# A change to a kernel

A Trainium2 kernel in Tile for eight cores. Each change is traced through the code before it is run; then its result is given, and at the end why.

## The inputs

From the reference program:

~~~python
kernel_name = 'mk_adaln_d1_jaxref_r4_eddf33'
~~~

The reference program's inputs, by name, type and shape, before any split over the cores:

~~~text
L0_attn_x: bfloat16 [16, 1024, 256]
L0_attn_q_w: bfloat16 [256, 256]
L0_attn_q_b: bfloat16 [256]
L0_attn_k_w: bfloat16 [256, 256]
L0_attn_k_b: bfloat16 [256]
L0_attn_v_w: bfloat16 [256, 256]
L0_attn_v_b: bfloat16 [256]
L0_attn_o_w: bfloat16 [256, 256]
L0_attn_o_b: bfloat16 [256]
L0_ffn_w_gate: bfloat16 [704, 256]
L0_ffn_w_up: bfloat16 [704, 256]
L0_ffn_w_down: bfloat16 [256, 704]
L0_c: bfloat16 [16, 256]
L0_wmod: bfloat16 [256, 1536]
~~~

## The kernel

This version passes the check below. Parts that the changes do not touch are left out, as marked.

~~~python
import numpy as np
import concourse.bass as bass
import concourse.tile as tile
from concourse import mybir
from contextlib import ExitStack
F32 = mybir.dt.float32
BF = mybir.dt.bfloat16
F16 = mybir.dt.float16
I32 = mybir.dt.int32
I16 = mybir.dt.int16
ACT = mybir.ActivationFunctionType
OP = mybir.AluOpType
X = mybir.AxisListType.X
D, H, HD, S, I = 256, 16, 16, 1024, 704
CR = 63
def input_shard_spec():
    ax = ("core_a", "core_b", "hbm")
    return {
        "L0_attn_x": (ax, None, None),
        "L0_c": (ax, None),
        "L0_ffn_w_gate": (ax, None),
        "L0_ffn_w_up": (ax, None),
        "L0_ffn_w_down": (ax, None),
    }
def _consts(nc):
# ... lines 26 to 28 left out
    hi = ali.astype(np.float16)
    lo = (ali - hi.astype(np.float32)).astype(np.float16)
# ... lines 31 to 41 left out
    B = -60000.0
    msk = np.stack([np.where(f > p, B, 0.0), np.where(f > p + 64, B, 0.0),
                    np.where(p > f, B, 0.0), np.where(p + 64 > f, B, 0.0)], 1)
    msk = np.concatenate([msk, msk], 0).astype(np.float16)
    i64 = np.concatenate([np.eye(64), np.eye(64)], 0).astype(np.float16)
# ... lines 47 to 49 left out
    c["msk"] = nc.inline_tensor(msk, name="c_msk")
    c["i64"] = nc.inline_tensor(i64, name="c_i64")
# ... lines 52 to 56 left out
    def __init__(self):
        self.t = {"PE": 0.0, "ACT": 0.0, "DVE": 0.0, "POOL": 0.0}
        self.ready = {}
        self.cur = "main"
    def add(self, eng, cost, lat):
        t0 = max(self.t[eng], self.ready.get(self.cur, 0.0))
        self.t[eng] = t0 + cost
        self.ready[self.cur] = t0 + cost + lat
def _n(ap):
    n = 1
    for d in ap.shape[1:]:
        n *= d
    return n
class _Eng:
    def __init__(self, eng, plan, key):
        self._e, self._p, self._k = eng, plan, key
    def __getattr__(self, name):
# ... lines 74 to 77 left out
        def call(*a, **kw):
# ... lines 79 to 86 left out
            elif k == "DVE":
# ... lines 88 to 95 left out
                elif out.dtype == F16:
                    c = n * 0.0007 + 0.06
                else:
                    c = n * 0.00104 + 0.07
                p.add(k, c, 0.08)
            else:
                c = n * 0.0011 + 0.25 if name == "tensor_scalar" else n * 0.0021 + 0.1
                p.add(k, c, 0.15)
            return f(*a, **kw)
        return call
def kernel(tc, ins, outs):
    nc = tc.nc
    plan = _Plan()
    V, G, A, PE = (_Eng(e, plan, k) for e, k in ((nc.vector, "DVE"), (nc.gpsimd, "POOL"), (nc.scalar, "ACT"), (nc.tensor, "PE")))
    SP = nc.sync
# ... lines 111 to 113 left out
    with ExitStack() as es:
        cp = es.enter_context(tc.sbuf_pool(name="const", bufs=1))
        bp = es.enter_context(tc.sbuf_pool(name="batch", bufs=2))
        wp = es.enter_context(tc.sbuf_pool(name="work", bufs=2))
        pp = es.enter_context(tc.sbuf_pool(name="pexp", bufs=6))
        stp = es.enter_context(tc.psum_pool(name="st", bufs=3))
        op = es.enter_context(tc.psum_pool(name="acc", bufs=1))
        xp = es.enter_context(tc.psum_pool(name="mxp", bufs=1))
        mp = es.enter_context(tc.psum_pool(name="misc", bufs=2))
        def ps(shape, dt=F32):
            return mp.tile(shape, dt, name="mps", tag="mps")
        cs = cp.tile([2, D], BF, name="cs")
        SP.dma_start(cs[:], c_in[:, :])
        xs = []
        for b in range(2):
            xt = cp.tile([128, 8, D], BF, name=f"xt{b}")
            xs.append(xt)
        def load_x(b, q):
            SP.dma_start(xs[b][:, 4 * q:4 * q + 4, :], x_in[b, 512 * q:512 * q + 512, :].rearrange("(t p) f -> p t f", p=128))
        load_x(0, 0)
        wm = cp.tile([128, 2, 6 * D], BF, name="wm")
        A.dma_start(wm[:], ins["L0_wmod"].rearrange("(k p) f -> p k f", p=128))
        id32 = cp.tile([128, 128], F32, name="id32")
        id16 = cp.tile([128, 128], F16, name="id16")
        nid16 = cp.tile([128, 128], F16, name="nid16")
        msk = cp.tile([128, 4, 128], F16, name="msk")
        i64 = cp.tile([128, 64], F16, name="i64")
        A.dma_start(id32[:], consts["id32"][:, :])
        SP.dma_start(id16[:], consts["id16"][:, :])
        wns = {}
        for nm in ("k", "q", "v", "o"):
            wn = wp.tile([128, 2, D], BF, name="wn", bufs=2)
            (A if nm in "qk" else SP).dma_start(wn[:], ins[f"L0_attn_{nm}_w"].rearrange("(k p) f -> p k f", p=128))
            wns[nm] = wn
        bcol = cp.tile([128, 3, 2], BF, name="bcol")
        for i, nm in enumerate(("q", "k", "v")):
            SP.dma_start(bcol[:, i, :], ins[f"L0_attn_{nm}_b"].rearrange("(k p) -> p k", p=128))
        SP.dma_start(nid16[:], consts["nid16"][:, :])
        SP.dma_start(msk[:], consts["msk"][:, :, :])
        SP.dma_start(i64[:], consts["i64"][:, :])
        idb = cp.tile([128, 128], BF, name="idb")
        V.tensor_copy(idb[:], id16[:])
        zero = cp.tile([128, 136], F16, name="zero")
        V.memset(zero[:], 0.0)
        QA, KA, VA = {}, {}, {}
        def alloc_attn(b, c):
            qa = bp.tile([128, 8, 512], F16, name="QA", bufs=2)
            ka = bp.tile([128, 8, 512], F16, name="KA", bufs=3)
            va = bp.tile([128, 4, H, HD + 1], F16, name="VA", bufs=4)
            for j in range(2):
                SP.dma_start(qa[64 * j + 48:64 * j + 64, :, :], consts["qaug"][j, :, :, :])
                SP.dma_start(ka[64 * j + 48:64 * j + 64, :, :], consts["kaug"][c, j, :, :, :])
            G.memset(va[:, :, :, HD:HD + 1], 1.0)
            QA[b, c], KA[b, c], VA[b, c] = qa, ka, va
        ct = cp.tile([2, D], F32, name="ct")
        A.activation(ct[:], cs[:], ACT.Tanh, scale=0.5)
        V.scalar_tensor_tensor(ct[:], ct[:], 1.0, cs[:], op0=OP.add, op1=OP.mult)
        c2 = ct
        V.tensor_scalar(c2[:], ct[:], 128.0, None, op0=OP.mult)
        sT = cp.tile([128, 2, 2], F32, name="sT")
        p0 = ps([128, 2, 2])
        for k in range(2):
            PE.transpose(p0[:, k, :], c2[:, 128 * k:128 * k + 128], id32[0:2, 0:2])
        V.tensor_copy(sT[:], p0[:])
        sH = cp.tile([128, 2, 2], F16, name="sH")
        sL = cp.tile([128, 2, 2], F16, name="sL")
        V.tensor_copy(sH[:], sT[:])
        V.tensor_sub(sL[:], sT[:], sH[:])
        modT = cp.tile([128, 4, 2], F32, name="modT")
# ... lines 183 to 190 left out
        ones = cp.tile([128, 128], F16, name="ones")
        V.memset(ones[:], 1.0)
        wT = {}
        def load_wT(nm):
            t = cp.tile([128, 2, D], BF, name=f"w{nm}T")
            p0 = ps([128, 2, D], BF)
            for k in range(2):
                for m in range(2):
                    PE.transpose(p0[:, k, 128 * m:128 * m + 128], wns[nm][:, m, 128 * k:128 * k + 128], idb[:])
            if nm == "q":
                A.activation(t[:], p0[:], ACT.Copy, scale=0.25)
            else:
                A.activation(t[:], p0[:], ACT.Copy)
            wT[nm] = t
        for nm in ("k", "q", "v"):
            load_wT(nm)
        bc32 = cp.tile([128, 3, 2], F32, name="bc32")
        V.tensor_copy(bc32[:], bcol[:])
        V.tensor_scalar(bc32[:, 0, :], bcol[:, 0, :], 0.25, None, op0=OP.mult)
        def ln_acc(mv, tiles, a, e):
            for i in range(a, e):
                st6 = wp.tile([128, 6], F32, name="st6", bufs=4)
                V.bn_stats(st6[:], tiles[i])
                V.bn_aggr(mv[:, i, :], st6[:])
        def ln_fin(mv, nt):
            v = wp.tile([128, 4], F32, name="lnv")
            y = wp.tile([128, 4], F32, name="lny")
            a = wp.tile([128, 4], F32, name="lna")
            nb = wp.tile([128, 4], F32, name="lnb")
            V.tensor_scalar(v[:, :nt], mv[:, :nt, 1], 1e-5, None, op0=OP.add)
            V.tensor_scalar(y[:, :nt].bitcast(I32), v[:, :nt].bitcast(I32), 1, None, op0=OP.logical_shift_right)
            V.tensor_scalar(y[:, :nt].bitcast(I32), y[:, :nt].bitcast(I32), -1.0, float(0x5F3759DF), op0=OP.mult, op1=OP.add)
            for _ in range(3):
# ... lines 224 to 226 left out
            V.scalar_tensor_tensor(nb[:, :nt], mv[:, :nt, 0], -1.0, y[:, :nt], op0=OP.mult, op1=OP.mult)
            return y, nb
        qk_ready = set()
        used = [0]
        pend1, pend2 = [], []
        freed = []
        def acq(k=0):
            while True:
                for t in [t for t in freed if t <= plan.t["PE"]]:
                    freed.remove(t)
                    used[0] -= 1
                if used[0] < (1 if pend1 else 2):
                    break
                yield
            used[0] += 1
        def rel(k=0):
            freed.append(plan.ready[plan.cur])
        def qkv(b, hf):
            sc = nc.dram_tensor(f"sc{b}{hf}", [2, 2, 256, 512], F16)
            tl = [xs[b][:, 4 * hf + t, :] for t in range(4)]
            mv = wp.tile([128, 4, 2], F32, name="mv", bufs=4)
            ln_acc(mv, tl, 0, 2)
# ... lines 249 to 252 left out
            hH = bp.tile([128, 2, 512], F16, name="hH")
            hL = bp.tile([128, 2, 512], F16, name="hL", bufs=1)
            nh = [wp.tile([128, 2, D], F32, name="hx", bufs=4) for _ in range(2)]
            for t in range(4):
                G.tensor_scalar(nh[t // 2][:, t % 2, :], tl[t], r[:, t:t + 1], nb[:, t:t + 1], op0=OP.mult, op1=OP.add)
            yield
            yield
            for k in range(2):
                yield from acq()
                p0 = ps([128, 512])
                for t in range(4):
                    PE.transpose(p0[:, 128 * t:128 * t + 128], nh[t // 2][:, t % 2, 128 * k:128 * k + 128], id32[:])
                yield
                h32 = wp.tile([128, 512], F32, name="h32")
                A.activation(hH[:, k, :], p0[:], ACT.Identity, bias=modT[:, k, b:b + 1], scale=modT[:, 2 + k, b:b + 1])
                A.activation(h32[:], p0[:], ACT.Identity, bias=modT[:, k, b:b + 1], scale=modT[:, 2 + k, b:b + 1])
                rel()
                G.tensor_sub(hL[:, k, :], h32[:], hH[:, k, :])
                yield
            alloc_attn(b, hf)
            for nm, dst, i in (("k", KA[b, hf], 1), ("q", QA[b, hf], 0)):
                for m in range(2):
                    hi = wp.tile([128, 512], F16, name="hi", bufs=3)
                    lo = wp.tile([128, 512], F16, name="lo", bufs=3)
                    yield from acq()
                    p0 = ps([128, 512])
                    nn = 0
                    for s_ in (hH, hL):
                        for k in range(2):
# ... lines 282 to 284 left out
                    bias = bc32[:, i, m:m + 1]
                    A.activation(hi[:], p0[:], ACT.Identity, bias=bias)
                    if (b, hf) == (0, 0):
                        V.scalar_tensor_tensor(lo[:], p0[:], bias, hi[:], op0=OP.add, op1=OP.subtract)
                    else:
                        f32 = wp.tile([128, 512], F32, name="h32")
                        A.activation(f32[:], p0[:], ACT.Identity, bias=bias)
                        G.tensor_sub(lo[:], f32[:], hi[:])
                    rel()
                    SP.dma_start(sc[i, 0, 128 * m:128 * m + 128, :], hi[:])
                    SP.dma_start(sc[i, 1, 128 * m:128 * m + 128, :], lo[:])
                    yield
                for s_, w in enumerate((0, 1, 0) if nm == "k" else (0, 0, 1)):
                    for j in range(2):
                        (A if (b, hf) == (0, 0) and j else SP).dma_start(dst[64 * j + 16 * s_:64 * j + 16 * s_ + 16, :, :],
                                     sc[i, w, :, :].rearrange("(g j d) c -> j d g c", j=2, d=16)[j])
            for t2 in range(2):
                yield from acq()
                p0 = ps([128, 2, D])
                for t in range(2):
                    for k in range(2):
                        o = 128 * (2 * t2 + t)
                        PE.matmul(p0[:, t, :], lhsT=hH[:, k, o:o + 128], rhs=wT["v"][:, k, :], start=k == 0, stop=k == 1)
                yield
                A.activation(VA[b, hf][:, 2 * t2:2 * t2 + 2, :, 0:HD], p0[:].rearrange("p t (h d) -> p t h d", d=HD), ACT.Copy)
                rel()
                yield
            qk_ready.add((b, hf))
        def max_ops(b, c, g):
            qa = QA[b, c]
            W = c + 1
            mx = wp.tile([128, 2, 4, W], F32, name=f"mx{c}", bufs=4)
            out_ = []
            def op(t, cc):
                nk = 512 if cc < c else 128 * (t + 1)
                last = cc == c
                px = xp.tile([128, 2, 512], F32, name="xps")
                for j in range(2):
                    o = 64 * j
                    PE.matmul(px[:, j, :nk], lhsT=qa[o:o + CR, g, 128 * t:128 * t + 128], rhs=KA[b, cc][o:o + CR, g, 0:nk],
                              start=True, stop=not last, tile_position=(o, 0), skip_group_check=True)
                if last:
                    for u in range(2):
                        for j in range(2):
                            o = 64 * j
                            PE.matmul(px[:, j, nk - 128 + 64 * u:nk - 64 + 64 * u], lhsT=msk[o:o + 64, 2 + u, :], rhs=i64[o:o + 64, :],
                                      start=False, stop=u == 1, tile_position=(o, 0), skip_group_check=True)
                V.tensor_reduce(mx[:, :, t, cc], px[:, :, :nk], axis=X, op=OP.max)
            def fin0():
                m16 = wp.tile([128, 8], F16, name="m16", bufs=6)
                if W == 1:
                    V.tensor_copy(m16[:], mx[:].rearrange("p j t w -> p (j t w)"))
                else:
                    V.tensor_tensor(m16[:].rearrange("p (j t) -> p j t", j=2), mx[:, :, :, 0], mx[:, :, :, 1], op=OP.max)
                return m16
            def fin1(m16):
                pT = ps([8, 128])
                PE.matmul(pT[:], lhsT=m16[:], rhs=nid16[:], start=True, stop=True)
                return pT
            def fin2(pT):
                mT = wp.tile([8, 128], F16, name="mT")
                V.tensor_copy(mT[:], pT[:])
                for j in range(2):
                    SP.dma_start(qa[64 * j + CR:64 * j + CR + 1, g, :], mT[4 * j:4 * j + 4, :])
            return [(op, t, cc) for t in range(4) for cc in range(W)], fin0, fin1, fin2
        def stage_max(b, c, gg):
            qa = QA[b, c]
            W = c + 1
            mx = wp.tile([128, 2, 2, 4, W], F32, name=f"mx{c}")
            for g2 in range(2):
                g = 2 * gg + g2
                for t in range(4):
                    for cc in range(W):
                        nk = 512 if cc < c else 128 * (t + 1)
                        for j in range(2):
                            o = 64 * j
                            p0 = xp.tile([128, 512], F32, name="xps")
                            last = cc == c
                            PE.matmul(p0[:, :nk], lhsT=qa[o:o + CR, g, 128 * t:128 * t + 128], rhs=KA[b, cc][o:o + CR, g, 0:nk],
                                      start=True, stop=not last, tile_position=(o, 0), skip_group_check=True)
                            if last:
                                for u in range(2):
                                    PE.matmul(p0[:, nk - 128 + 64 * u:nk - 64 + 64 * u], lhsT=msk[o:o + 64, 2 + u, :], rhs=i64[o:o + 64, :],
                                              start=False, stop=u == 1, tile_position=(o, 0), skip_group_check=True)
                            V.tensor_reduce(mx[:, j, g2, t, cc:cc + 1], p0[:, :nk], axis=X, op=OP.max)
            m16 = wp.tile([128, 16], F16, name="m16")
            if c == 0:
                V.tensor_copy(m16[:], mx[:].rearrange("p j g t w -> p (j g t w)"))
            else:
                V.tensor_tensor(m16[:].rearrange("p (j g t) -> p j g t", j=2, g=2), mx[:, :, :, :, 0], mx[:, :, :, :, 1], op=OP.max)
            pT = ps([16, 128])
            PE.matmul(pT[:], lhsT=m16[:], rhs=nid16[:], start=True, stop=True)
            mT = wp.tile([16, 128], F16, name="mT")
            V.tensor_copy(mT[:], pT[:])
            for j in range(2):
                SP.dma_start(qa[64 * j + CR:64 * j + CR + 1, 2 * gg:2 * gg + 2, :], mT[8 * j:8 * j + 8, :])
        Os, Ps, Abs = {}, {}, {}
        def qk_exp(b, c, g, kt):
            qa = QA[b, c]
            q0 = max(0, 128 * kt - 512 * c)
            n = 512 - q0
            ka = KA[b, kt // 4]
            kc = 128 * (kt % 4)
            sts = [stp.tile([128, 512], F32, name="sps") for j in range(2)]
            for j in range(2):
                o = 64 * j
                PE.matmul(sts[j][:, :n], lhsT=ka[o:o + 64, g, kc:kc + 128], rhs=qa[o:o + 64, g, q0:512],
                          start=True, stop=kt < 4 * c, tile_position=(o, 0), skip_group_check=True)
            if kt >= 4 * c:
                for u in range(2):
                    for j in range(2):
                        o = 64 * j
                        PE.matmul(sts[j][:, 64 * u:64 * u + 64], lhsT=msk[o:o + 64, u, :], rhs=i64[o:o + 64, :], start=False,
                                  stop=u == 1, tile_position=(o, 0), skip_group_check=True)
            pj = []
            for j in range(2):
                P = pp.tile([128, 512], BF, name="P")
                A.activation(P[:, :n], sts[j][:, :n], ACT.Exp)
                pj.append(P)
            Ps[b, c, g, kt] = pj
        def pv(b, c, g, kt):
            q0 = max(0, 128 * kt - 512 * c)
            if kt == 0:
                O = op.tile([128, 4, 2, HD + 1], F32, name="O")
                Os[b, c, g] = O
                PE.matmul(O[:].rearrange("p a b c -> p (a b c)"), lhsT=zero[:, 0:128], rhs=zero[:, 0:136], start=True, stop=False, skip_group_check=True)
            O = Os[b, c, g]
            pj = Ps.pop((b, c, g, kt))
            for j in range(2):
                for qt in range(q0 // 128, 4):
                    off = 128 * qt - q0
                    PE.matmul(O[:, qt, j, :], lhsT=pj[j][:, off:off + 128], rhs=VA[b, kt // 4][:, kt % 4, 2 * g + j, :],
                              start=False, stop=kt == 4 * c + qt, skip_group_check=True)
            if kt == 4 * c + 3:
                Ab = Abs[b, c]
                R = wp.tile([128, 4, 2], F32, name="R")
                V.reciprocal(R[:], O[:, :, :, HD])
                V.tensor_tensor(Ab[:, :, 32 * g:32 * g + 32].rearrange("p t (j d) -> p t j d", j=2), O[:, :, :, 0:HD],
                                R[:].unsqueeze(3).broadcast_to([128, 4, 2, HD]), op=OP.mult)
        C22 = float(2 ** 22)
        def quant32(src, dst, P, nb):
            mx = wp.tile([128, 32], F32, name="qmx", bufs=4)
            rs = wp.tile([128, 32], F32, name="qrs", bufs=4)
            V.tensor_reduce(mx[:P, :nb], src, axis=X, op=OP.max, apply_absolute_value=True)
            yield
            V.tensor_scalar(mx[:P, :nb], mx[:P, :nb], (1.0 + 2.0 ** -22) / 6.0, 1e-12, op0=OP.mult, op1=OP.max)
            yield
            V.reciprocal(rs[:P, :nb], mx[:P, :nb])
            y = wp.tile([128, 32, 16], F32, name="qy", bufs=4)
            m = wp.tile([128, 32, 16], F32, name="qm", bufs=4)
# ... lines 435 to 437 left out
            yield
            V.tensor_scalar(m[:P, :nb].bitcast(I32), y[:P, :nb].bitcast(I32), 0x7F800000, None, op0=OP.bitwise_and)
            yield
            V.tensor_scalar(m[:P, :nb], m[:P, :nb], 1.0, 1.5 * C22, op0=OP.max, op1=OP.mult)
            G.tensor_tensor(y[:P, :nb], y[:P, :nb], m[:P, :nb], op=OP.add)
            G.tensor_tensor(q[:P, :nb], y[:P, :nb], m[:P, :nb], op=OP.subtract)
# ... lines 444 to 447 left out
        def quant16(src, dst, nb):
            mx = wp.tile([128, 44], F32, name="hmx", bufs=4)
            rs = wp.tile([128, 44], F32, name="hrs", bufs=4)
# ... lines 451 to 455 left out
            y = wp.tile([128, 44, 16], F16, name="hy", bufs=4)
            m = wp.tile([128, 44, 16], F16, name="hm", bufs=4)
# ... lines 458 to 470 left out
        NW = 2 * 88 * 2 + 6 * 32
        wall = cp.tile([128, 8, NW], F16, name="wall")
        def ffn_weights():
            wmine = cp.tile([128, NW], F16, name="wmine")
            G.memset(wmine[:], 0.0)
            for i, nm in enumerate(("gate", "up")):
                wn = wp.tile([88, D], BF, name="fwn")
                SP.dma_start(wn[:], ins[f"L0_ffn_w_{nm}"][:, :])
                wq = wp.tile([88, D], F16, name="fwq")
# ... lines 480 to 488 left out
            wn = wp.tile([32, I], BF, name="fwn2", bufs=1)
            SP.dma_start(wn[:], ins["L0_ffn_w_down"][:, :])
            wq = wp.tile([32, I], F16, name="fwq2", bufs=1)
# ... lines 492 to 496 left out
            for k in range(6):
                P = 128 if k < 5 else 64
# ... lines 499 to 516 left out
        def w_gu(i, k, q):
            return wall[:, 2 * q:2 * q + 2, 176 * i + 88 * k:176 * i + 88 * k + 88]
        rowmod, woG, boG = {}, [], []
        def rowmods():
            sHB = wp.tile([128, 2, 2, 128], F16, name="xq", bufs=4)
            sLB = wp.tile([128, 2, 2, 128], F16, name="xq", bufs=4)
            sH32 = cp.tile([128, 2, 2], F32, name="sH32")
            sL32 = cp.tile([128, 2, 2], F32, name="sL32")
# ... lines 525 to 530 left out
            for b in range(2):
                for sec, nm in ((2, "ga"), (3, "sb"), (4, "cb"), (5, "gb")):
# ... lines 533 to 540 left out
                    t = cp.tile([128, D], F32, name=f"{nm}{b}")
# ... lines 542 to 545 left out
                    else:
                        sg = wp.tile([128, D], F32, name="y0", bufs=3)
                        mg = wp.tile([128, D], F32, name="y0", bufs=3)
# ... lines 549 to 559 left out
            obr = cp.tile([1, D], BF, name="obr")
            SP.dma_start(obr[:], ins["L0_attn_o_b"][:].unsqueeze(0))
            one1 = cp.tile([1, 128], BF, name="one1")
            V.memset(one1[:], 1.0)
            bvB = cp.tile([128, 2, 128], BF, name="bvB")
# ... lines 565 to 571 left out
            for b in range(2):
                t = wp.tile([128, D], F32, name="y0", bufs=3)
                V.tensor_tensor(t[:], pbo[:], rowmod["ga", b][:], op=OP.mult)
                bh = cp.tile([1, D], F16, name=f"boH{b}")
                bl = cp.tile([1, D], F16, name=f"boL{b}")
                V.tensor_copy(bh[:], t[0:1, :])
                V.tensor_sub(bl[:], t[0:1, :], bh[:])
                hl = cp.tile([2, D], F16, name=f"boG{b}")
# ... lines 580 to 584 left out
            for b in range(2):
                hi = cp.tile([128, 2, D], F16, name=f"woH{b}")
                lo = cp.tile([128, 2, D], F16, name=f"woL{b}")
                for k in range(2):
                    w32 = wp.tile([128, D], F32, name="y0", bufs=3)
# ... lines 590 to 594 left out
        def bcn(t, n):
            return t[:].unsqueeze(1).broadcast_to([128, n, D])
        def ffn(b, c, t0, n, pa=None, bk=0):
            pa = pa or ps
            Ab = Abs[b, c]
            x1 = bp.tile([128, 2, D], F32, name="x1", bufs=4)
# ... lines 601 to 606 left out
            aT = bp.tile([128, 2, 2, 128], F16, name="aT", bufs=3)
# ... lines 608 to 624 left out
            mv = wp.tile([128, 4, 2], F32, name="mv", bufs=4)
# ... lines 626 to 628 left out
            h2 = wp.tile([128, 2, D], F32, name="hx", bufs=4)
# ... lines 630 to 636 left out
            xq = wp.tile([128, 2, D], F16, name="xq", bufs=4)
# ... lines 638 to 644 left out
            xT = bp.tile([128, 2, 2, 128], F16, name="xT", bufs=4)
# ... lines 646 to 648 left out
            ym = bp.tile([128, 2, D], BF, name="ym", bufs=4)
            yms[b, c, t0] = ym
            hhs = {}
            def gu(t):
                hh = wp.tile([128, I], F16, name="hh", bufs=4)
                hhs[t] = hh
                for q in range(4):
                    yield from acq(bk)
                    pg = pa([128, 2, 176])
                    for i in range(2):
                        for k in range(2):
                            PE.matmul(pg[:, i, :].rearrange("p (r n) -> p r n", r=2), lhsT=xT[:, t, k, :], rhs=w_gu(i, k, q), start=k == 0, stop=k == 1)
                    yield
                    th = wp.tile([128, 176], F32, name="th")
                    A.activation(th[:], pg[:, 0, :], ACT.Tanh, scale=0.5)
                    V.scalar_tensor_tensor(th[:], th[:], 1.0, pg[:, 0, :], op0=OP.add, op1=OP.mult)
                    V.tensor_tensor(hh[:, 176 * q:176 * q + 176], th[:], pg[:, 1, :], op=OP.mult)
                    rel(bk)
                    yield
            def rest(t):
                hq = hhs[t]
                yield from quant16(hhs[t][:].rearrange("p (a e) -> p a e", e=16), hq[:].rearrange("p (a e) -> p a e", e=16), 44)
                yield from acq(bk)
                pT2 = pa([128, 6, 128], F16)
                for k in range(6):
                    P = 128 if k < 5 else 64
                    PE.transpose(pT2[:P, k, :], hq[:, 128 * k:128 * k + P], id16[:])
                yield
                hT = wp.tile([128, 6, 128], F16, name="hT", bufs=4)
                A.activation(hT[:, 0:5, :], pT2[:, 0:5, :], ACT.Copy)
                A.activation(hT[:64, 5, :], pT2[:64, 5, :], ACT.Copy)
                rel(bk)
                yield
                yield from acq(bk)
                p0 = pa([128, D])
                for k in range(6):
                    P = 128 if k < 5 else 64
                    PE.matmul(p0[:].rearrange("p (r n) -> p r n", r=8), lhsT=hT[:P, k, :], rhs=wall[:P, :, 352 + 32 * k:384 + 32 * k], start=k == 0, stop=k == 5)
                yield
                y0 = wp.tile([128, D], F32, name="y0", bufs=3)
                A.activation(y0[:], p0[:], ACT.Copy, scale=0.5)
                rel(bk)
                G.tensor_tensor(y0[:], y0[:], rowmod["gb", b][:], op=OP.mult)
                G.tensor_tensor(ym[:, t, :], y0[:], x1[:, t, :], op=OP.add)
            yield from gu(0)
            if n == 1:
                yield from rest(0)
            else:
                a, e = gu(1), rest(0)
                while a or e:
                    if a and next(a, 1):
                        a = None
                    if e and next(e, 1):
                        e = None
                    yield
                yield from rest(1)
            ready.append((b, c, t0, n))
        yms, ready = {}, []
        def gathers():
            while True:
# ... lines 709 to 713 left out
                every = nc.dram_tensor(f"ev{b}{c}{t0}", [8, 128, ns * D], BF)
                stack = ExitStack()
                cc = stack.enter_context(tc.collective(replica_groups=[list(range(8))], shared_outs=[every[:, :, :]], sems=1))
                (recv,) = cc.sems
                yield
                cc.remote_dma_broadcast_einops(every[:, :, :], ym[:, :ns, :].rearrange("p t f -> p (t f)"), remote_sem=recv, repeat="R p f -> S R p f")
                for _ in range(10 if not tail[0] else 0):
                    yield
                cc.wait_inc(recv, 16, acquire=[every[:, :, :]])
# ... lines 723 to 726 left out
                yield
        tail = [False]
        def run(*gens):
            for g_ in gens:
                yield from g_
        def waitfor(cond):
            while not cond():
                yield
        def lazy(f, *a):
            yield from f(*a)
        steps = [(b, c, g, kt) for b in range(2) for c in range(2) for g in range(8) for kt in range(4 * c + 4)]
        first = {}
        for i, (b, c, g, kt) in enumerate(steps):
            if kt == 0:
                first[b, c, g] = i
        LAT = 5
        load_x(0, 1)
        plan.cur = "P"
        for _ in qkv(0, 0):
            plan.t["PE"] = max(plan.t.values()) + 0.1
        load_x(1, 0)
        load_x(1, 1)
# ... lines 749 to 753 left out
        def pull_group():
            b, c, g = groups[gi[0]]
            gi[0] += 1
            ops, fin0, fin1, fin2 = max_ops(b, c, g)
            ln, S0 = 4 * c + 4, first[b, c, g]
            for k, o in enumerate(ops):
                maxq.append([S0 - LAT - ln + (k + 1) * ln / len(ops), o, (b, c, g, fin0, fin1, fin2) if k == len(ops) - 1 else None])
        crow = {}
        def max_fin(force=False):
            if pend2 and (force or plan.ready["fin"] <= plan.t["PE"]):
                plan.cur = "fin"
                key, f, pT = pend2.pop(0)
                f(pT)
                rel()
                crow[key] = plan.ready["fin"] + 2.9
                return True
            for t in [t for t in freed if t <= plan.t["PE"]]:
                freed.remove(t)
                used[0] -= 1
            if pend1 and not pend2 and used[0] < 2 and (force or pend1[0][3] <= plan.t["PE"]):
                key, f1, f2, _, m16 = pend1.pop(0)
                plan.cur = "fin"
                plan.ready["fin"] = 0.0
                used[0] += 1
                pend2.append((key, f2, f1(m16)))
                return True
            return False
        def do_max(i, force=False):
            if not maxq:
                if gi[0] == len(groups) or groups[gi[0]][:2] not in qk_ready:
                    return False
                pull_group()
            if len(pend1) >= 3 or maxq[0][0] > i or not (force or plan.ready.get("mx", 0) <= plan.t["PE"]):
                return False
            plan.cur = "mx"
            _, (f, t, cc), fin = maxq.pop(0)
            f(t, cc)
            if fin:
                m16 = fin[3]()
                pend1.append((fin[:3], fin[4], fin[5], plan.ready["mx"], m16))
            return True
        pro = run(rowmods(), ffn_weights(), qkv(0, 1))
        plan.cur = "P"
        while do_max(-1, True):
            while max_fin(True):
                pass
            plan.cur = "P"
            plan.t["PE"] = max(plan.t.values()) + 0.1
            for _ in range(4):
                next(pro, None)
        while max_fin(True) or pend1:
            plan.t["PE"] = max(plan.t.values()) + 0.1
        plan.cur = "P"
        for _ in pro:
            plan.t["PE"] = max(plan.t.values()) + 0.1
        t0_ = max(plan.t.values())
        for k in plan.t:
            plan.t[k] = t0_
        streams = {
            "Q": run(waitfor(att(0, 0)), lazy(qkv, 1, 0), waitfor(att(0, 1)), lazy(qkv, 1, 1)),
            "A": run(waitfor(att(0, 0)), lazy(ffn, 0, 0, 0, 2), waitfor(att(0, 1)),
                     lazy(ffn, 0, 1, 0, 2), waitfor(att(1, 0)), lazy(ffn, 1, 0, 0, 2)),
            "B": run(waitfor(att(0, 0)), lazy(ffn, 0, 0, 2, 2), waitfor(att(0, 1)),
                     lazy(ffn, 0, 1, 2, 2), waitfor(att(1, 0)), lazy(ffn, 1, 0, 2, 2)),
            "G": gathers(),
        }
        def idle():
            now = plan.t["PE"]
            plan.t["PE"] = min([t for t in [*plan.ready.values(), *freed] if t > now], default=now + 0.2)
        def pump(names):
            some = False
            for nm in names:
                if nm in streams and plan.ready.get(nm, 0) <= plan.t["PE"] + 0.05:
                    plan.cur = nm
                    before = dict(plan.t)
                    if next(streams[nm], 1) is not None:
                        del streams[nm]
                    some |= before != plan.t
            return some
        with tc.manual_schedule(engines={mybir.EngineType.PE, mybir.EngineType.Activation, mybir.EngineType.DVE, mybir.EngineType.Pool}):
            prev = None
            order = ["A", "B"]
            exps = [0.0] * 3
            for i, st_ in enumerate(steps):
                b, c, g, kt = st_
                if g == 0 and kt == 0:
                    Abs[b, c] = bp.tile([128, 4, D], F16, name="Ab")
                if kt == 0:
                    while (b, c, g) not in crow:
                        if not max_fin(True) and not do_max(i + 99, True):
                            if not pump(["Q", "A", "B"]):
                                idle()
                gate = max(exps[1], crow[b, c, g] if kt == 0 else 0.0)
                while plan.t["PE"] < gate:
                    order.reverse()
                    if not (max_fin() or do_max(i + 6) or pump(["Q"] + order)):
                        break
                key = f"s{i}"
                plan.cur = key
                plan.ready[key] = gate
                qk_exp(*st_)
                exps = [exps[2], plan.t["ACT"] - 0.45, plan.t["ACT"]]
                start = plan.t["PE"]
                next(streams["G"])
                while plan.t["PE"] < start + 0.9:
                    order.reverse()
                    if not (max_fin() | do_max(i + 4) | pump(["Q"] + order)):
                        break
                if prev:
                    plan.cur = pkey
                    pv(*prev)
                    if prev[2:] == (7, 4 * prev[1] + 3):
                        done_chunks.add(prev[:2])
                prev, pkey = st_, key
            plan.cur = pkey
            pv(*prev)
            done_chunks.add((1, 1))
            tail[0] = True
            todo = [0, 1, 2, 3]
            while len(streams) > 1 or ready or todo:
                while todo and len(streams) < 5:
                    t = todo.pop(0)
                    streams[f"T{t}"] = ffn(1, 1, t, 1)
                names = [n_ for n_ in streams if n_ != "G"]
                if not pump(names):
                    idle()
                next(streams["G"])
            for k in range(3):
                next(streams["G"])
~~~

## The check

Each version is built for the chip and then run in the instruction-level simulator with its race detector on. The run must end, and the outputs must be finite and agree with the reference within bounds. A version can fail by a data race, a semaphore race, a deadlock, NaN or inf, wrong values, a read of memory that it has not written, or a refusal by the build. The simulator fills memory that was never written with NaN and refuses most reads of bytes that still belong to an earlier tile. Tile gives a tile its slot at its first write; tiles of one tag take their slots in the order in which the code first writes them, while other ready work may be reordered; a deadlock over slots is found when the kernel is built. The race detector takes semaphore waits and drains, with what follows from them, as order. Queue order serves between TensorE's matmuls and transposes, except in the row-tile case below; on another engine it does not order a compute instruction's write after an earlier compute instruction's read, whatever the distance. It also counts as data races, when nothing orders them, two engines on one PSUM bank and 32-partition quadrant, reads included; two matmuls from different row tiles of one tiling mode into one bank and quadrant; and two Pool instructions in which different Q7 cores both read or both write the same 16 partitions, the cores being counted from each operand's start partition. A wait on an engine's compute instruction covers its earlier compute instructions. Most reads of SBUF or PSUM bytes last written under another tensor's name are refused, padding included.

## Change 1, to the kernel above

~~~diff
--- before.py
+++ after.py
@@ -115,13 +115,17 @@
         cp = es.enter_context(tc.sbuf_pool(name="const", bufs=1))
         bp = es.enter_context(tc.sbuf_pool(name="batch", bufs=2))
         wp = es.enter_context(tc.sbuf_pool(name="work", bufs=2))
-        pp = es.enter_context(tc.sbuf_pool(name="pexp", bufs=6))
-        stp = es.enter_context(tc.psum_pool(name="st", bufs=3))
+        pp = es.enter_context(tc.sbuf_pool(name="pexp", bufs=3))
+        stp = es.enter_context(tc.psum_pool(name="st", bufs=2))
         op = es.enter_context(tc.psum_pool(name="acc", bufs=1))
         xp = es.enter_context(tc.psum_pool(name="mxp", bufs=1))
-        mp = es.enter_context(tc.psum_pool(name="misc", bufs=2))
+        mp = es.enter_context(tc.psum_pool(name="misc", bufs=1))
         def ps(shape, dt=F32):
             return mp.tile(shape, dt, name="mps", tag="mps")
+        def ps1(shape, dt=F32):
+            return stp.tile(shape, dt, name="sps", tag="sps")
+        def ps2(shape, dt=F32):
+            return xp.tile(shape, dt, name="xps", tag="xps")
         cs = cp.tile([2, D], BF, name="cs")
         SP.dma_start(cs[:], c_in[:, :])
         xs = []
@@ -142,7 +146,7 @@
         SP.dma_start(id16[:], consts["id16"][:, :])
         wns = {}
         for nm in ("k", "q", "v", "o"):
-            wn = wp.tile([128, 2, D], BF, name="wn", bufs=2)
+            wn = wp.tile([128, 2, D], BF, name="wn", bufs=1)
             (A if nm in "qk" else SP).dma_start(wn[:], ins[f"L0_attn_{nm}_w"].rearrange("(k p) f -> p k f", p=128))
             wns[nm] = wn
         bcol = cp.tile([128, 3, 2], BF, name="bcol")
@@ -227,21 +231,25 @@
             V.scalar_tensor_tensor(nb[:, :nt], mv[:, :nt, 0], -1.0, y[:, :nt], op0=OP.mult, op1=OP.mult)
             return y, nb
         qk_ready = set()
-        used = [0]
+        used = [0, 0, 0]
+        CAP = (1, 2, 1)
         pend1, pend2 = [], []
-        freed = []
+        freed = [[], [], []]
+        def settle(k):
+            for t in [t for t in freed[k] if t <= plan.t["PE"]]:
+                freed[k].remove(t)
+                used[k] -= 1
         def acq(k=0):
             while True:
-                for t in [t for t in freed if t <= plan.t["PE"]]:
-                    freed.remove(t)
-                    used[0] -= 1
-                if used[0] < (1 if pend1 else 2):
+                settle(k)
+                if used[k] < CAP[k] and not (k == 0 and pend1):
                     break
                 yield
-            used[0] += 1
+            used[k] += 1
         def rel(k=0):
-            freed.append(plan.ready[plan.cur])
-        def qkv(b, hf):
+            freed[k].append(plan.ready[plan.cur])
+        def qkv(b, hf, pa=None, bk=0):
+            pa = pa or ps
             sc = nc.dram_tensor(f"sc{b}{hf}", [2, 2, 256, 512], F16)
             tl = [xs[b][:, 4 * hf + t, :] for t in range(4)]
             mv = wp.tile([128, 4, 2], F32, name="mv", bufs=4)
@@ -258,24 +266,24 @@
             yield
             yield
             for k in range(2):
-                yield from acq()
-                p0 = ps([128, 512])
+                yield from acq(bk)
+                p0 = pa([128, 512])
                 for t in range(4):
                     PE.transpose(p0[:, 128 * t:128 * t + 128], nh[t // 2][:, t % 2, 128 * k:128 * k + 128], id32[:])
                 yield
                 h32 = wp.tile([128, 512], F32, name="h32")
                 A.activation(hH[:, k, :], p0[:], ACT.Identity, bias=modT[:, k, b:b + 1], scale=modT[:, 2 + k, b:b + 1])
                 A.activation(h32[:], p0[:], ACT.Identity, bias=modT[:, k, b:b + 1], scale=modT[:, 2 + k, b:b + 1])
-                rel()
+                rel(bk)
                 G.tensor_sub(hL[:, k, :], h32[:], hH[:, k, :])
                 yield
             alloc_attn(b, hf)
             for nm, dst, i in (("k", KA[b, hf], 1), ("q", QA[b, hf], 0)):
                 for m in range(2):
-                    hi = wp.tile([128, 512], F16, name="hi", bufs=3)
-                    lo = wp.tile([128, 512], F16, name="lo", bufs=3)
-                    yield from acq()
-                    p0 = ps([128, 512])
+                    hi = wp.tile([128, 512], F16, name="hi", bufs=2)
+                    lo = wp.tile([128, 512], F16, name="lo", bufs=2)
+                    yield from acq(bk)
+                    p0 = pa([128, 512])
                     nn = 0
                     for s_ in (hH, hL):
                         for k in range(2):
@@ -290,7 +298,7 @@
                         f32 = wp.tile([128, 512], F32, name="h32")
                         A.activation(f32[:], p0[:], ACT.Identity, bias=bias)
                         G.tensor_sub(lo[:], f32[:], hi[:])
-                    rel()
+                    rel(bk)
                     SP.dma_start(sc[i, 0, 128 * m:128 * m + 128, :], hi[:])
                     SP.dma_start(sc[i, 1, 128 * m:128 * m + 128, :], lo[:])
                     yield
@@ -299,15 +307,15 @@
                         (A if (b, hf) == (0, 0) and j else SP).dma_start(dst[64 * j + 16 * s_:64 * j + 16 * s_ + 16, :, :],
                                      sc[i, w, :, :].rearrange("(g j d) c -> j d g c", j=2, d=16)[j])
             for t2 in range(2):
-                yield from acq()
-                p0 = ps([128, 2, D])
+                yield from acq(bk)
+                p0 = pa([128, 2, D])
                 for t in range(2):
                     for k in range(2):
                         o = 128 * (2 * t2 + t)
                         PE.matmul(p0[:, t, :], lhsT=hH[:, k, o:o + 128], rhs=wT["v"][:, k, :], start=k == 0, stop=k == 1)
                 yield
                 A.activation(VA[b, hf][:, 2 * t2:2 * t2 + 2, :, 0:HD], p0[:].rearrange("p t (h d) -> p t h d", d=HD), ACT.Copy)
-                rel()
+                rel(bk)
                 yield
             qk_ready.add((b, hf))
         def max_ops(b, c, g):
@@ -318,7 +326,7 @@
             def op(t, cc):
                 nk = 512 if cc < c else 128 * (t + 1)
                 last = cc == c
-                px = xp.tile([128, 2, 512], F32, name="xps")
+                px = xp.tile([128, 2, 512], F32, name="xps", tag="xps")
                 for j in range(2):
                     o = 64 * j
                     PE.matmul(px[:, j, :nk], lhsT=qa[o:o + CR, g, 128 * t:128 * t + 128], rhs=KA[b, cc][o:o + CR, g, 0:nk],
@@ -385,22 +393,19 @@
             n = 512 - q0
             ka = KA[b, kt // 4]
             kc = 128 * (kt % 4)
-            sts = [stp.tile([128, 512], F32, name="sps") for j in range(2)]
+            st = stp.tile([128, 2, 512], F32, name="sps", tag="sps")
             for j in range(2):
                 o = 64 * j
-                PE.matmul(sts[j][:, :n], lhsT=ka[o:o + 64, g, kc:kc + 128], rhs=qa[o:o + 64, g, q0:512],
+                PE.matmul(st[:, j, :n], lhsT=ka[o:o + 64, g, kc:kc + 128], rhs=qa[o:o + 64, g, q0:512],
                           start=True, stop=kt < 4 * c, tile_position=(o, 0), skip_group_check=True)
             if kt >= 4 * c:
                 for u in range(2):
                     for j in range(2):
                         o = 64 * j
-                        PE.matmul(sts[j][:, 64 * u:64 * u + 64], lhsT=msk[o:o + 64, u, :], rhs=i64[o:o + 64, :], start=False,
+                        PE.matmul(st[:, j, 64 * u:64 * u + 64], lhsT=msk[o:o + 64, u, :], rhs=i64[o:o + 64, :], start=False,
                                   stop=u == 1, tile_position=(o, 0), skip_group_check=True)
-            pj = []
-            for j in range(2):
-                P = pp.tile([128, 512], BF, name="P")
-                A.activation(P[:, :n], sts[j][:, :n], ACT.Exp)
-                pj.append(P)
+            pj = pp.tile([128, 2, 512], BF, name="P")
+            A.activation(pj[:, :, :n], st[:, :, :n], ACT.Exp)
             Ps[b, c, g, kt] = pj
         def pv(b, c, g, kt):
             q0 = max(0, 128 * kt - 512 * c)
@@ -413,7 +418,7 @@
             for j in range(2):
                 for qt in range(q0 // 128, 4):
                     off = 128 * qt - q0
-                    PE.matmul(O[:, qt, j, :], lhsT=pj[j][:, off:off + 128], rhs=VA[b, kt // 4][:, kt % 4, 2 * g + j, :],
+                    PE.matmul(O[:, qt, j, :], lhsT=pj[:, j, off:off + 128], rhs=VA[b, kt // 4][:, kt % 4, 2 * g + j, :],
                               start=False, stop=kt == 4 * c + qt, skip_group_check=True)
             if kt == 4 * c + 3:
                 Ab = Abs[b, c]
@@ -674,7 +679,7 @@
                     P = 128 if k < 5 else 64
                     PE.transpose(pT2[:P, k, :], hq[:, 128 * k:128 * k + P], id16[:])
                 yield
-                hT = wp.tile([128, 6, 128], F16, name="hT", bufs=4)
+                hT = wp.tile([128, 6, 128], F16, name="hT", bufs=3)
                 A.activation(hT[:, 0:5, :], pT2[:, 0:5, :], ACT.Copy)
                 A.activation(hT[:64, 5, :], pT2[:64, 5, :], ACT.Copy)
                 rel(bk)
@@ -742,7 +747,7 @@
         LAT = 5
         load_x(0, 1)
         plan.cur = "P"
-        for _ in qkv(0, 0):
+        for _ in qkv(0, 0, ps1, 1):
             plan.t["PE"] = max(plan.t.values()) + 0.1
         load_x(1, 0)
         load_x(1, 1)
@@ -767,10 +772,8 @@
                 rel()
                 crow[key] = plan.ready["fin"] + 2.9
                 return True
-            for t in [t for t in freed if t <= plan.t["PE"]]:
-                freed.remove(t)
-                used[0] -= 1
-            if pend1 and not pend2 and used[0] < 2 and (force or pend1[0][3] <= plan.t["PE"]):
+            settle(0)
+            if pend1 and not pend2 and used[0] < 1 and (force or pend1[0][3] <= plan.t["PE"]):
                 key, f1, f2, _, m16 = pend1.pop(0)
                 plan.cur = "fin"
                 plan.ready["fin"] = 0.0
@@ -819,7 +822,7 @@
         }
         def idle():
             now = plan.t["PE"]
-            plan.t["PE"] = min([t for t in [*plan.ready.values(), *freed] if t > now], default=now + 0.2)
+            plan.t["PE"] = min([t for t in [*plan.ready.values(), *freed[0], *freed[1], *freed[2]] if t > now], default=now + 0.2)
         def pump(names):
             some = False
             for nm in names:
@@ -833,17 +836,17 @@
         with tc.manual_schedule(engines={mybir.EngineType.PE, mybir.EngineType.Activation, mybir.EngineType.DVE, mybir.EngineType.Pool}):
             prev = None
             order = ["A", "B"]
-            exps = [0.0] * 3
+            exps = [0.0] * 2
             for i, st_ in enumerate(steps):
                 b, c, g, kt = st_
                 if g == 0 and kt == 0:
-                    Abs[b, c] = bp.tile([128, 4, D], F16, name="Ab")
+                    Abs[b, c] = bp.tile([128, 4, D], F16, name="Ab", bufs=4)
                 if kt == 0:
                     while (b, c, g) not in crow:
                         if not max_fin(True) and not do_max(i + 99, True):
                             if not pump(["Q", "A", "B"]):
                                 idle()
-                gate = max(exps[1], crow[b, c, g] if kt == 0 else 0.0)
+                gate = max(exps[0], crow[b, c, g] if kt == 0 else 0.0)
                 while plan.t["PE"] < gate:
                     order.reverse()
                     if not (max_fin() or do_max(i + 6) or pump(["Q"] + order)):
@@ -852,10 +855,10 @@
                 plan.cur = key
                 plan.ready[key] = gate
                 qk_exp(*st_)
-                exps = [exps[2], plan.t["ACT"] - 0.45, plan.t["ACT"]]
+                exps = [exps[1], plan.t["ACT"] + 0.1]
                 start = plan.t["PE"]
                 next(streams["G"])
-                while plan.t["PE"] < start + 0.9:
+                while plan.t["PE"] < start + 1.2:
                     order.reverse()
                     if not (max_fin() | do_max(i + 4) | pump(["Q"] + order)):
                         break
@@ -873,7 +876,7 @@
             while len(streams) > 1 or ready or todo:
                 while todo and len(streams) < 5:
                     t = todo.pop(0)
-                    streams[f"T{t}"] = ffn(1, 1, t, 1)
+                    streams[f"T{t}"] = ffn(1, 1, t, 1, *((ps1, 1), (ps1, 1), (ps2, 2), (ps, 0))[t])
                 names = [n_ for n_ in streams if n_ != "G"]
                 if not pump(names):
                     idle()
~~~

### Trace

1. Hunks in order.
   - Pools: `pexp` 6→3, `st` 3→2, `misc` 2→1. New `ps1` (pool `st`, tag `sps`) and `ps2` (pool `mxp`, tag `xps`).
   - `wn` bufs 2→1.
   - Accounting: `used` and `freed` become three lists, with `CAP = (1, 2, 1)`, `settle`, and `acq`/`rel` per bank class.
   - `qkv` takes `pa, bk`; `hi`/`lo` bufs 3→2.
   - `max_ops`: explicit tag `xps`.
   - `qk_exp`: one `[128, 2, 512]` PSUM tile, one Exp, one P tile; `pv` indexes `pj[:, j, ...]`.
   - `hT` 4→3; `qkv(0, 0, ps1, 1)`; `max_fin` limit 2→1; `idle` reads three lists.
   - `exps` has two entries; `Ab` bufs 2→4; pacing 0.9→1.2.
   - Tail: T0 and T1 use `ps1`, T2 `ps2`, T3 `ps`.

2. PSUM count. Before: `st` 3 one-bank tiles, `acc` 1 (4·2·17·4 = 544 B), `mxp` 2 banks (4 KiB), `misc` 2; the sum is 8. After: `st` 2 × 4 KiB = 4 banks, `acc` 1, `mxp` 2, `misc` 1; the sum is 8. The Trainium skill gives 8 banks of 2 KiB per partition, so this fits exactly.

3. SBUF count per partition. P: 6 × 1 KiB becomes 3 × 2 KiB, no change. `wn` −1024 B. `hi` and `lo` −1024 B each. `hT` −1536 B. `Ab` is 4·256·2 = 2048 B, two more, +4096 B. Net −512 B, so space closes.

4. `qk_exp`: may the two row tiles meet in one bank? `st[:, j, :n]` starts at byte 2048·j, so row tile 0 writes the first bank and row tile 64 the second. The mask matmuls write `st[:, j, 64 * u:64 * u + 64]`, in the same bank as their own start matmul. `start=True` clears written-bits in its own bank only, so j=1 does not disturb j=0. No collision.

5. Exp reads `st[:, :, :n]` across two banks. The skill's advanced page states that one instruction can read multiple PSUM banks on trn2. The element count is at most 1024 and the output is bf16 in SBUF. Are all bytes written? For c=0, kt=3: q0=384, n=128; both j write columns 0:128, and Exp reads and writes the same columns. `pv` with qt=3 has off=0 and reads 0:128. For c=1, kt=0, n=512, qt=3 reads 384:512. Every read is covered.

6. Slot rotation in the main loop. Step i writes `sps` slot i mod 2; its previous holder i−2 had its Exp emitted two steps earlier. P: when step i writes, tiles i−1 and i are live, since `pv(i−1)` follows `qk_exp(i)`; tile i−3 already has its `pv` emitted. Three slots are enough. `gate` uses `exps[0]`, the entry of i−2, which matches two slots. It is only a timing plan; Tile still supplies the actual waits.

7. `wn` with one slot. First writes are k, q, v, o; `load_wT` consumes k, q, v in that order. q's DMA needs k's transposes, which need `idb` from `id16`, whose DMA is written before the loop. Could the q DMA on the ACT queue block the Tanh that precedes k's transposes through the single `mps` slot? This part stands before `manual_schedule`, so ready work may pass: Tanh depends only on `cs`, and the DMA is not ready until the slot frees. The chain Tanh → `sT` → k transposes → q DMA has no cycle. The read of `wns["o"]` is in left-out lines.

8. `mps` with one slot: can two tiles be live at once? In `acq`, `used[k] < CAP[k] and not (k == 0 and pend1)` is needed. `max_fin` takes the slot only with `not pend2 and used[0] < 1`, and its `rel()` follows `f(pT)`. Each holder therefore emits its readers before another PE write is emitted. In the printed part of `qkv`, `gu` and `rest`, no stream holds one tile while acquiring another.

9. Python livelock in the prologue: `while max_fin(True) or pend1` no longer advances `pro`. Could `pro` hold the slot there? Thresholds for group g are 4g−8+k, so with i=−1 exactly groups 0 and 1 run, eight ops. After the eighth, if `pro` holds the slot, `pend1` is non-empty, and `for _ in range(4): next(pro, None)` runs. In `qkv` one `next` reaches `rel(bk)`, and the following `acq` is barred by `pend1`. PE time then rises by 0.1 per trip, so `settle(0)` frees the slot. `rowmods` and `ffn_weights` are partly left out, so their hold lengths cannot be traced.

10. The main loop's `while (b, c, g) not in crow`: if A holds `mps`, `max_fin(True)` fails, `do_max` stops at three entries in `pend1`, then `pump` steps A and it releases. If nothing moves, `idle` advances PE to the next entry in `ready` or `freed`, default +0.2. No livelock appears.

11. `qkv(0, 0, ps1, 1)`: at most two `sps` tiles, `CAP[1]` = 2, each one bank inside a 4 KiB slot. Leftover `freed[1]` entries are settled by the first tail `acq(1)`. In the tail no `qk_exp` or `max_ops` call remains, as every group needed its `crow`; so `ps1` and `ps2` follow earlier tiles whose readers are already emitted.

12. `hT` with three slots, four tail streams. Each stream has one live `hT`, from its ACT copies to the matmuls after the next `acq(bk)`. Question: T3's copy may be emitted with T0–T2 still unread, so ACT waits on a PE matmul emitted later. A cycle needs a PE instruction ahead of T0's matmul that depends on ACT work behind T3's copy. `plan.add` makes ACT times monotone, so T0's `ready` is the earliest; `pump` steps a stream only when its `ready` has come. T0's bank is its own freed one (class 1 holds 2 for two streams), so T0's matmul is emitted ahead of PE work depending on T3's copy. A wait is possible; a cycle is not seen.

13. `hi`/`lo` with two slots: the third write waits for the `sc` DMA of two trips before. That DMA is on SP, and depends on ACT, DVE or Pool work already emitted. It ends as a plain wait.

14. `Ab` with four slots: one per chunk, so no reuse at all; this removes a wait. `hT[64:, 5]` stays unread, as reads use `[:P]`.

15. Weighing. No printed line gives a certain fault. The riskiest new access is the two-bank Exp on the shared `sps` slot, closed by `st[:, j, ...]` placing each row tile in its own bank. Residual doubt lies with the three-slot `hT` in the tail and with left-out users of the single `mps` slot. The forecast is that the version passes.

Verdict before the run: it passes the check (chance of passing: 77 in 100).

### Result

The version deadlocked.

~~~text
concourse.bass_interp.DeadlockException: Deadlock detected!
Tile hh_6199 (needed by I-6221, InstTensorTensor from kernel.py::104) is waiting for a slot of tag 'hh' (without tag= or offset=, a tile's tag is its name) of pool 'work' (bufs=4); all of that tag's slots are held by hh_5875, hh_6097, hh_6164, hh_6170.
Tile sps_6227 (needed by I-6228, InstMatmult from kernel.py::104) is waiting for a slot of tag 'sps' (without tag= or offset=, a tile's tag is its name) of pool 'st' (bufs=2); all of that tag's slots are held by sps_6200, sps_6222.
Tile th_6236 (needed by I-6237, InstActivation from kernel.py::104) is waiting for a slot of tag 'th' (without tag= or offset=, a tile's tag is its name) of pool 'work' (bufs=2); all of that tag's slots are held by th_6218, th_6232.
If the tiles on a line above must be live at the same time, raise bufs= for their tag or give some of them another tag.
Core 0, ins I-6229, InstMatmult from kernel.py::104 deadlocked waiting for instruction I-6228, InstMatmult from kernel.py::104 to start in instruction I-6229
Core 0, ins I-6230, InstMatmult from kernel.py::104 deadlocked waiting for instruction I-6229, InstMatmult from kernel.py::104 to start in instruction I-6230
Core 0, ins I-6241, InstActivation from kernel.py::104 d
~~~

## Trying a fix

The message (cut in its last line) has `hh_6199`, first written by DVE's I-6221, waiting behind four holders. `ffn` with `n=2` keeps two `hh` tiles, since `gu(1)` runs beside `rest(0)`. The tail admits T0 and T1 by `len(streams) < 5` while A, B and G are still there, so up to 2+2+1+1 = 6 tiles can be unread over four slots. The holders' `quant16` work and transposes can then stand behind I-6221 on in-order engines. `sps_6227` and `th_6236` likely starve from that. The set-off is likely the `ps1`/`ps2` line: T0 and T1 get their own banks while A and B share the single `mps` slot. A repair can bound unread `hh` tiles at four. Counting A and B double at admission does so without SBUF, where more `bufs` would cost 1408 B each.

~~~diff
--- before.py
+++ after.py
@@ -875,5 +875,5 @@
             todo = [0, 1, 2, 3]
             while len(streams) > 1 or ready or todo:
-                while todo and len(streams) < 5:
+                while todo and len(streams) + ("A" in streams) + ("B" in streams) < 5:
                     t = todo.pop(0)
                     streams[f"T{t}"] = ffn(1, 1, t, 1, *((ps1, 1), (ps1, 1), (ps2, 2), (ps, 0))[t])
~~~

With A, B and G the sum is 5 and no T stream starts; with one of A or B, two start, giving 2+1+1 = 4 `hh` tiles; with neither, four start, again 4. Each later `hh` write then waits only for readers already emitted. No memory is added. The remaining risk is `hT`, whose three slots still meet four T streams, and the timing of left-out lines. Both look smaller than the fault closed, so a pass is likelier than not. Chance of passing: 77 in 100.

The patched version passed the check.

The run confirms that weighted admission ends the deadlock and that three `hT` slots suffice in this order. It does not show which streams held the slots, and the patched version was not run on a chip. The bound of four unread `hh` tiles is sufficient, not necessary: more may be admitted if the last reader of some holder is always emitted ahead of the write that needs its slot. The patch cures the fault. It gives up overlap: no tail stream starts beside both A and B, and two instead of three beside one. `hT` with `bufs=3` still meets four T streams, guarded by planned times only.

## Why change 1 failed

A tile's slot is freed only after its last use, for `hh` a read, and under `manual_schedule` that use must be emitted before a first write that needs the slot, or at least not behind work which that write blocks. `acq` counts PSUM banks, not `hh` tiles, so it cannot ensure this. The rule comes from the code and agrees with the message. Before the change all streams shared two `mps` slots, and that throttle with its order likely protected these lines; no run isolated it.

On a chip. The build stops while the instructions are being ordered, so no program exists and nothing reaches a chip.

The trace in hindsight. Step 12 went wrong. It counted "four tail streams" and only `hT`, as if `A` and `B` had ended; `len(streams) > 1` with `len(streams) < 5` lets them coexist with tail streams. Its argument that `plan.add` keeps ACT times monotone proves nothing about slots: `_Plan` has no count for `hh`, `th` or `hT`, and `freed` entries are planned times, not real releases.

Step 8 checked that no stream holds a PSUM tile while acquiring another. Yet `hh`, first written after the first `acq(bk)` of its `gu`, is held across the other three there and the first one in `rest`. Step 11 examined the new `ps1`/`ps2` arguments only for leftover bank users, not for the loss of the common throttle. No step visited `name="hh", bufs=4`.

Step 15 left its doubt with `hT` and the single `mps` slot, and its forecast was false. The old kernel has the same admission line and the same `bufs=4` for `hh`, so reading the diff alone does not show the shortage. The PSUM and SBUF counts of steps 2 and 3 and the thresholds of step 9 stand. The patched version leaves the banks and `bufs` of change 1 as they were.

To carry over. When a change gives generator streams separate PSUM classes under a manual schedule, recount every SBUF tag that each stream holds across its `acq` calls, weighting streams that hold two tiles, against `bufs` for the largest admitted set, late streams of the previous phase included.
